# A change to a kernel

A Trainium2 kernel in Tile for eight cores. Each change is traced through the code before it is run; then its result is given, and at the end why.

## The inputs

From the reference program:

~~~python
kernel_name = 'mk_xattn_ffn_d2_seqx_r4_a006cb'
~~~

The reference program's inputs, by name, type and shape, before any split over the cores:

~~~text
x: bfloat16 [4, 512, 512]
ctx_1024: bfloat16 [4, 512, 256]
fside_BxSx2_0: bfloat16 [4, 512, 2]
L0_xattn_Wq: bfloat16 [128, 256]
L0_xattn_bq: bfloat16 [128]
L0_xattn_Wk: bfloat16 [128, 256]
L0_xattn_bk: bfloat16 [128]
L0_ffn_gate_w: bfloat16 [8, 512]
L0_ffn_gate_proj: bfloat16 [8, 352, 512]
L0_ffn_up_proj: bfloat16 [8, 352, 512]
L0_ffn_down_proj: bfloat16 [8, 512, 352]
L1_xattn_Wq: bfloat16 [512, 512]
L1_xattn_Wkv: bfloat16 [256, 1024]
L1_xattn_Wout: bfloat16 [512, 512]
L1_xattn_bout: bfloat16 [512]
L1_ffn_Wg: bfloat16 [1408, 512]
L1_ffn_Wu: bfloat16 [1408, 512]
L1_ffn_Wd: bfloat16 [512, 1408]
L1_ffn_Wr: bfloat16 [8, 512]
L1_ffn_Ag: bfloat16 [8, 16, 512]
L1_ffn_Bg: bfloat16 [8, 1408, 16]
L1_ffn_Au: bfloat16 [8, 16, 512]
L1_ffn_Bu: bfloat16 [8, 1408, 16]
L1_ffn_Ad: bfloat16 [8, 16, 1408]
L1_ffn_Bd: bfloat16 [8, 512, 16]
~~~

## The kernel

This version passes the check below. Parts that the changes do not touch are left out, as marked.

~~~python
import numpy as np
import concourse.bass as bass
from concourse import mybir
BF = mybir.dt.bfloat16
FH = mybir.dt.float16
F32 = mybir.dt.float32
U32 = mybir.dt.uint32
A = mybir.AluOpType
AF = mybir.ActivationFunctionType
X = mybir.AxisListType.X
EPS = 1e-5
CORES = [list(range(8))]
FO = (0, 128, 224)
def input_shard_spec():
    return {
        "x": (("core_a", "core_b"), "hbm", None),
        "ctx_1024": (("core_a", "core_b"), None, None),
        "fside_BxSx2_0": (("core_a", "core_b"), None, None),
    }
def _const_table():
    f = 10000.0 ** (-np.arange(4, dtype=np.float64) / 4)
    fk = np.tile(np.concatenate([f, f]), (128, 1))
    iota8 = np.tile(np.arange(8), (128, 1))
    rows = (np.arange(128) >= 32).astype(np.float32)[:, None]
    return np.concatenate([fk, iota8, rows, np.eye(128)], axis=1).astype(np.float32)
def _slot_table():
    slots = np.tile(np.arange(128) - 1000.0, (128, 1))
    before = np.triu(np.ones((128, 128)), 1)
    return np.concatenate([slots, before], axis=1).astype(np.float16)
def kernel(tc, ins, outs):
    nc = tc.nc
    V, S, G, T, D = nc.vector, nc.scalar, nc.gpsimd, nc.tensor, nc.sync
    from contextlib import ExitStack
    es = ExitStack()
    with es:
        cst = es.enter_context(tc.sbuf_pool(name="cst", bufs=1))
        wrk = es.enter_context(tc.sbuf_pool(name="wrk", bufs=2))
# ... lines 38 to 40 left out
        def ct(shape, dt, name):
            return cst.tile(shape, dt, name=name)
        PB = {"s": 3, "gu": 2, "acc": 1, "aacc": 1, "av": 1}
        def bank(tag, name, shape=None, dt=F32):
            return ps.tile(shape or [128, 512], dt, name=name, tag=tag, bufs=PB[tag])
        RB = {"pe": 6, "rp": 2, "l12": 2, "l3": 2, "l4": 2}
        def r1k(name, tag, dt=FH, shape=None):
            return wrk.tile(shape or [128, 512], dt, name=name, tag=tag, bufs=RB[tag])
        TB = {"lT12": 4, "lT3": 2, "lT4": 4}
        ET = mybir.EngineType
        xt = [ct([128, 512], BF, f"xt{t}") for t in range(2)]
        tab = ct([128, 145], F32, "tab")
        bqk = ct([128, 2], BF, "bqk")
# ... lines 54 to 60 left out
        slots, before = tab2[:, 0:128], tab2[:, 128:256]
# ... lines 62 to 70 left out
        S.dma_start(out=bqk[:, 1:2], in_=ins["L0_xattn_bk"].rearrange("(p o) -> p o", o=1))
        S.dma_start(out=xt[0][:], in_=ins["x"][0, 0:128, :])
        S.dma_start(out=xt[1][:], in_=ins["x"][0, 128:256, :])
        S.dma_start(out=tab[:], in_=tab_d[:, :])
        S.dma_start(out=tab2[:], in_=tab2_d[:, :])
# ... lines 76 to 87 left out
        iota8 = tab[:, 8:16]
        rowm = tab[:, 16:17]
        identF = tab[:, 17:145]
        rw = ct([16, 512], BF, "rw")
        wkv = wrk.tile([128, 2, 1024], BF, name="wkv", tag="wkvo", bufs=1)
# ... lines 93 to 101 left out
        bnat = [
            cst.tile([128, 8, 176], BF, name="bgn"),
            cst.tile([128, 8, 176], BF, name="bun"),
            cst.tile([128, 8, 64], BF, name="bdn"),
        ]
        for c in range(4):
            r = slice(c * 704, (c + 1) * 704)
            q = slice(c * 1024, (c + 1) * 1024)
            gT.append(w0w.tile([128, 4, 704], BF, name=f"gT{c}"))
            uT.append(w0w.tile([128, 4, 704], BF, name=f"uT{c}"))
            d01.append(w0w.tile([128, 2, 1024], BF, name=f"d01_{c}"))
            d2.append(w0w.tile([128, 1, 1024], BF, name=f"d2_{c}"))
# ... lines 114 to 132 left out
        def rope_angles():
            V.tensor_tensor(
                out=ang[:, 1].rearrange("p j (c h) -> p j c h", c=2),
                in0=pos[:].unsqueeze(3).to_broadcast([128, 6, 2, 4]),
                in1=fk[:].unsqueeze(1).to_broadcast([128, 6, 2, 4]),
                op=A.mult,
            )
            V.tensor_scalar_add(ang[:, 0], ang[:, 1], float(np.pi / 2))
            MAGIC = 12582912.0
            V.tensor_scalar(
                out=kk1[:], in0=ang[:], scalar1=float(1 / (2 * np.pi)), scalar2=MAGIC, op0=A.mult, op1=A.add
            )
            V.tensor_scalar(
                out=kk1[:], in0=kk1[:], scalar1=MAGIC, scalar2=float(-2 * np.pi), op0=A.subtract, op1=A.mult
            )
            V.tensor_tensor(out=kk1[:], in0=kk1[:], in1=ang[:], op=A.add)
        def rope_tables():
            S.activation(out=sc[:], in_=kk1[:], func=AF.Sin)
            G.tensor_copy(C16[:], sc[:, 0].unsqueeze(3).to_broadcast([128, 6, 8, 2]))
            G.tensor_scalar(out=nS8[:], in0=sc[:, 1], scalar1=-1.0, scalar2=None, op0=A.mult)
        def ln_sums(src, nm):
            st = wrk.tile([128, 6], F32, name="st_" + nm, tag="st_" + nm, bufs=1)
            V.bn_stats(out=st[:], in_=src)
            return st
        def ln_stats(src, nm, st=None):
            st = st or ln_sums(src, nm)
            mv = wrk.tile([128, 2], F32, name="mv_" + nm, tag="mv_" + nm, bufs=1)
            ve = wrk.tile([128, 1], F32, name="ve_" + nm, tag="ve_" + nm, bufs=1)
            rs = wrk.tile([128, 1], F32, name="rs_" + nm, tag="rs_" + nm, bufs=1)
            V.bn_aggr(out=mv[:], in_=st[:])
            V.tensor_scalar_add(ve[:], mv[:, 1:2], EPS)
            G.tensor_tensor(out=rs[:], in0=ve[:], in1=mhalf[:], op=A.pow)
            return mv, rs
        def ln_apply(src, dst, stats):
            mv, rs = stats
            V.tensor_scalar(out=dst, in0=src, scalar1=mv[:, 0:1], scalar2=rs[:], op0=A.subtract, op1=A.mult)
        def layernorm(src, dst, nm):
            ln_apply(src, dst, ln_stats(src, nm))
        def top2(lg, nm):
            t8 = wrk.tile([128, 8], F32, name="t8" + nm, tag="t8" + nm[0])
            ix = wrk.tile([128, 8], U32, name="ix" + nm, tag="ix" + nm[0])
            ixf = wrk.tile([128, 2], F32, name="ixf" + nm, tag="ixf" + nm[0])
            oh = wrk.tile([128, 2, 8], F32, name="oh" + nm, tag="oh" + nm[0])
            V.max(out=t8[:], in_=lg)
            V.max_index(out=ix[:], in_max=t8[:], in_values=lg)
            V.tensor_copy(ixf[:], ix[:, 0:2])
            for s in range(2):
                V.tensor_scalar(out=oh[:, s, :], in0=iota8, scalar1=ixf[:, s : s + 1], scalar2=None, op0=A.is_equal)
            return t8, oh
        def transposed(src, nm, tag, eng, ltag):
            p = bank(tag, "tp" + nm, [128, 4, 128], FH)
            for k in range(4):
                T.transpose(p[:, k, :], src[:, k * 128 : (k + 1) * 128], identH[:])
            dst = wrk.tile([128, 4, 128], FH, name="lT" + nm, tag=ltag, bufs=TB[ltag])
            if eng is S:
                S.copy(dst[:], p[:])
            else:
                V.tensor_copy(dst[:], p[:])
            return dst
        gates = {}
        def gate_act(pg, F, tanh, key):
            g = gates[key] = wrk.tile([128, 2, 128], FH, name="ga", tag="ga", bufs=6)
            S.activation(
                out=g[:, 0:F], in_=pg[:, 0, 0:F], func=AF.Tanh if tanh else AF.Silu, scale=0.5 if tanh else 1.0
            )
        def gate_mul(pg, F, tanh, key):
            g = gates.pop(key)
            if tanh:
                V.scalar_tensor_tensor(
                    out=g[:, 0:F], in0=g[:, 0:F], scalar=1.0, in1=pg[:, 0, 0:F], op0=A.add, op1=A.mult
                )
            return g
        xr = [ct([128, 512], F32, f"xr{t}") for t in range(2)]
        l2T = []
        TANH = {(1, 0): False, (1, 1): False}
        CAP = 128
        marks, keys, tws = [], [], []
        selT = ct([128, 2, 8, 128], FH, "selT")
        flag0 = ct([1, 1], U32, "flag0")
        def select(kh, t, e4):
            es_ = slice(4 * e4, 4 * e4 + 4)
            V.tensor_tensor(
                out=selb[:, 0, t, es_],
                in0=slots.unsqueeze(1).to_broadcast([128, 4, 128]),
                in1=kh[:, es_].unsqueeze(2).to_broadcast([128, 4, 128]),
                op=A.is_equal,
            )
        def route0(t):
            p = bank("gu", "rt", [128, 8])
            for k in range(4):
                T.matmul(p[:], lhsT=l2T[t][:, k, :], rhs=rwT[:, k, 0:8], start=k == 0, stop=k == 3)
            yield
            lg = wrk.tile([128, 8], F32, name="lg", tag="lg")
            V.tensor_copy(lg[:], p[:])
            t8, oh = top2(lg[:], f"r{t}")
            m = wrk.tile([128, 8], FH, name="m", tag="m")
            marks.append(m)
            V.tensor_tensor(out=m[:], in0=oh[:, 0, :], in1=oh[:, 1, :], op=A.add)
            yield
            p = bank("gu", "sl", [128, 8])
            T.matmul(p[:], lhsT=before, rhs=m[:], start=True, stop=t == 0)
            if t:
                T.matmul(p[:], lhsT=one[:].to_broadcast([128, 128]), rhs=marks[0][:], start=False, stop=True)
                pc = bank("gu", "cn", [1, 8])
                for i in range(2):
                    T.matmul(pc[:], lhsT=one[:], rhs=marks[i][:], start=i == 0, stop=i == 1)
            yield
            kf = wrk.tile([128, 8], F32, name="kf", tag="kf")
            kh = wrk.tile([128, 8], FH, name="kh", tag="kh")
            keys.append(kf)
            V.scalar_tensor_tensor(out=kh[:], in0=m[:], scalar=-1000.0, in1=p[:], op0=A.mult, op1=A.add)
            select(kh, t, 0)
            yield
            select(kh, t, 1)
            if t:
                cmax = wrk.tile([1, 1], F32, name="cmax", tag="cmax")
                V.tensor_reduce(out=cmax[:], in_=pc[:], axis=X, op=A.max)
                V.tensor_scalar(out=flag0[:], in0=cmax[:], scalar1=float(CAP), scalar2=None, op0=A.is_gt)
            yield
            V.tensor_copy(kf[:], kh[:])
            w2 = wrk.tile([128, 2], F32, name="w2", tag="w2")
            ee = wrk.tile([128, 1], F32, name="ee", tag="ee")
            V.tensor_tensor(out=ee[:], in0=t8[:, 0:1], in1=t8[:, 1:2], op=A.subtract)
            S.activation(out=ee[:], in_=ee[:], func=AF.Tanh, scale=0.5)
            yield
            for k, sg in ((0, 0.5), (1, -0.5)):
                V.tensor_scalar(out=w2[:, k : k + 1], in0=ee[:], scalar1=sg, scalar2=0.5, op0=A.mult, op1=A.add)
            tw = wrk.tile([128, 8], F32, name="tw", tag="tw")
            twh = wrk.tile([128, 8], FH, name="twh", tag="twh")
            tws.append(tw)
            V.tensor_scalar(out=tw[:], in0=oh[:, 0, :], scalar1=w2[:, 0:1], scalar2=None, op0=A.mult)
            V.scalar_tensor_tensor(out=tw[:], in0=oh[:, 1, :], scalar=w2[:, 1:2], in1=tw[:], op0=A.mult, op1=A.add)
            V.tensor_copy(twh[:], tw[:])
            G.tensor_tensor(
                out=selb[:, 1, t],
                in0=selb[:, 0, t],
                in1=twh[:].unsqueeze(2).to_broadcast([128, 8, 128]),
                op=A.mult,
            )
            yield
        def slots_T(t):
            p = bank("gu", "selp", [128, 8, 128], FH)
            for e in range(8):
                T.transpose(p[:, e, :], selb[:, 1, t, e, :], identH[:])
            (S.copy if t else V.tensor_copy)(selT[:, t], p[:])
        def dispatch(e4):
            for d in range(4):
                p = bank("s" if d < 3 else "gu", "xg")
                for t in range(2):
                    T.matmul(
                        p[:],
                        lhsT=l2[t][:, d * 128 : (d + 1) * 128],
                        rhs=selb[:, 0, t, 4 * e4 : 4 * e4 + 4, :].rearrange("p e s -> p (e s)"),
                        start=t == 0,
                        stop=t == 1,
                    )
                (S.copy if d % 2 else V.tensor_copy)(
                    xg[:, 4 * e4 : 4 * e4 + 4, d, :], p[:].rearrange("p (e s) -> p e s", e=4)
                )
                yield
        def overflow():
            f = nc.values_load(flag0[0:1, 0:1], engines=(ET.PE, ET.DVE, ET.Activation))
            with tc.If(f > 0):
                for e in range(8):
                    sl = r1k("osl", "pe", FH, [128, 2, 2, 128])
                    for t in range(2):
                        k2 = wrk.tile([128, 1], F32, name="k2", tag="k2")
                        V.tensor_scalar_add(k2[:], keys[t][:, e : e + 1], -float(CAP))
                        V.tensor_scalar(out=sl[:, 0, t], in0=slots, scalar1=k2[:], scalar2=None, op0=A.is_equal)
                        V.tensor_scalar(
                            out=sl[:, 1, t], in0=sl[:, 0, t], scalar1=tws[t][:, e : e + 1], scalar2=None, op0=A.mult
                        )
                    p = bank("s", "ox", [128, 4, 128])
                    for d in range(4):
                        for t in range(2):
                            T.matmul(
                                p[:, d, :],
                                lhsT=l2[t][:, d * 128 : (d + 1) * 128],
                                rhs=sl[:, 0, t],
                                start=t == 0,
                                stop=t == 1,
                            )
                    xe = r1k("oxe", "pe", FH, [128, 4, 128])
                    V.tensor_copy(xe[:], p[:])
                    p = bank("s", "oT", [128, 2, 128], FH)
                    for t in range(2):
                        T.transpose(p[:, t, :], sl[:, 1, t], identH[:])
                    slT = r1k("oslT", "pe", FH, [128, 2, 128])
                    V.tensor_copy(slT[:], p[:])
                    y = bank("gu", "oy")
                    for c in range(3):
                        f0 = (e % 2) * 352 + FO[c]
                        pg = bank("s", "ogu", [128, 2, 128])
                        for gi, w in ((0, gT), (1, uT)):
                            for d in range(4):
                                T.matmul(
                                    pg[:, gi, :],
                                    lhsT=w[e // 2][:, d, f0 : f0 + 128],
                                    rhs=xe[:, d, :],
                                    start=d == 0,
                                    stop=d == 3,
                                )
                        g = wrk.tile([128, 2, 128], FH, name="ga", tag="ga", bufs=6)
                        S.activation(out=g[:, 0], in_=pg[:, 0], func=AF.Silu)
                        h = wrk.tile([128, 2, 128], BF, name="hw", tag="hw", bufs=4)
                        V.scalar_tensor_tensor(
                            out=h[:, 0], in0=pg[:, 1], scalar=rowm if c == 2 else 1.0, in1=g[:, 0], op0=A.mult, op1=A.mult
                        )
                        T.matmul(y[:], lhsT=h[:, 0], rhs=down_w(e, c), start=c == 0, stop=c == 2)
                    ye = r1k("oye", "pe", BF)
                    V.tensor_copy(ye[:], y[:])
                    for t in range(2):
                        y = bank("gu", "oo")
                        T.matmul(y[:], lhsT=slT[:, t], rhs=ye[:], start=True, stop=True)
                        V.tensor_tensor(out=xr[t][:], in0=y[:], in1=xr[t][:], op=A.add)
        Kx = ct([128, 8, 512], FH, "Kx")
        Vx = ct([128, 4, 32, 17], BF, "Vx")
        Qz = []
        krx = [ct([128, 32, 32], FH, f"krx{j}") for j in range(2)]
        qrx = [ct([128, 32, 32], FH, f"qrx{t}") for t in range(2)]
        def rope_steps(p, j, dst):
            ra = r1k("ra", "rp")
            rb = r1k("rb", "rp")
            V.tensor_tensor(
                out=ra[:].rearrange("p (h d) -> p h d", h=32),
                in0=p[:].rearrange("p (h d) -> p h d", h=32),
                in1=C16[:, j].rearrange("p a b -> p (a b)").unsqueeze(1).to_broadcast([128, 32, 16]),
                op=A.mult,
            )
            yield
            pv = p[:].rearrange("p (h d two) -> p h d two", h=32, two=2)
            rv = rb[:].rearrange("p (h d two) -> p h d two", h=32, two=2)
            for o, s in ((0, nS8[:, j]), (1, S8[:, j])):
                V.tensor_tensor(
                    out=rv[:, :, :, o], in0=pv[:, :, :, 1 - o], in1=s.unsqueeze(1).to_broadcast([128, 32, 8]), op=A.mult
                )
            yield
            V.tensor_tensor(
                out=dst[:, :, 0:16],
                in0=ra[:].rearrange("p (h d) -> p h d", h=32),
                in1=rb[:].rearrange("p (h d) -> p h d", h=32),
                op=A.add,
            )
            yield
        LIMIT = 200.0
        kn = ct([128, 4, 32], BF, "kn")
        knm = ct([128, 1], BF, "knm")
        kmax = ct([1, 1], F32, "kmax")
        def norms(src, dst, square=True):
            if square:
                sq = r1k("sq", "rp", BF, [128, 32, 16])
                G.tensor_tensor(out=sq[:], in0=src[:, :, 0:16], in1=src[:, :, 0:16], op=A.mult)
            else:
                sq = src
            for w in (8, 4, 2):
                G.tensor_tensor(out=sq[:, :, 0:w], in0=sq[:, :, 0:w], in1=sq[:, :, w : 2 * w], op=A.add)
            G.tensor_tensor(out=dst, in0=sq[:, :, 0], in1=sq[:, :, 1], op=A.add)
        def top_norm(col, out, tag):
            p = bank(tag, "tn", [1, 128])
            T.matmul(p[:], lhsT=col, rhs=identB[:], start=True, stop=True)
            V.tensor_reduce(out=out, in_=p[:], axis=X, op=A.max)
        unsafe = {}
        def check(t, qs, tag):
            qn = wrk.tile([128, 1], BF, name="qn", tag="qn")
            qmax = wrk.tile([1, 1], F32, name="qmax", tag="qmax")
            V.tensor_reduce(out=qn[:], in_=qs[:], axis=X, op=A.max)
            yield
            top_norm(qn[:], qmax[:], tag)
            flag = unsafe[t] = wrk.tile([1, 1], U32, name="flag", tag="flag")
            V.tensor_scalar(
                out=flag[:], in0=qmax[:], scalar1=kmax[:], scalar2=LIMIT * LIMIT, op0=A.mult, op1=A.is_ge
            )
        def place_queries(t, tag, split=False):
# ... lines 406 to 411 left out
            for gh in range(2):
                for i in range(4):
                    r = slice(32 * i, 32 * i + 32)
                    gs = slice(gh * 4, gh * 4 + 4)
                    if split and gh:
                        S.copy(Qz[t][r, gs, i, :], ps_[gh][r])
                    else:
                        V.tensor_copy(Qz[t][r, gs, i, :], ps_[gh][r])
                    if not split and i % 2:
                        yield
        def shift_queries(t, tag):
            f = nc.values_load(unsafe[t][0:1, 0:1], engines=(ET.PE, ET.DVE))
            with tc.If(f > 0):
                for g in range(8):
                    for i in range(4):
# ... lines 427 to 429 left out
                        mx = wrk.tile([128, 1], F32, name="mx", tag="mx", bufs=4)
# ... lines 431 to 434 left out
                for _ in place_queries(t, tag):
                    pass
        def clear_keys():
            G.memset(Vx[:, :, :, 16:17], 1.0)
            for j in range(2):
                G.memset(krx[j][:, :, 17:32], 0.0)
                G.memset(krx[j][:, :, 16:17], 256.0)
        def clear_queries(t):
            Qz.append(wrk.tile([128, 8, 4, 128], FH, name=f"Qz{t}", tag=f"qz{t}", bufs=1))
            for g in range(8):
                tc.keep_in_program_order(G.memset(Qz[t][:, g], 0.0))
        def vals(j, tag="av"):
            p = bank(tag, "vv")
            for c in range(2):
                T.matmul(
                    p[:],
                    lhsT=ctxT[:, c, j * 128 : (j + 1) * 128],
                    rhs=wkv[:, c, 512:1024],
                    start=c == 0,
                    stop=c == 1,
                )
            S.copy(Vx[:, j, :, 0:16], p[:].rearrange("p (h d) -> p h d", h=32))
        kps = {}
        def keys_mm(j):
            p = kps[j] = bank("av" if j else "aacc", "kk")
            for c in range(2):
                T.matmul(
                    p[:],
                    lhsT=ctxT[:, c, j * 128 : (j + 1) * 128],
                    rhs=wkv[:, c, 0:512],
                    start=c == 0,
                    stop=c == 1,
                )
        def keys_t(j):
            p = bank("av" if j else "aacc", "kxp", [128, 8, 128], FH)
            for g in range(8):
                T.transpose(
                    p[:, g, :], krx[j % 2][:, 4 * g : 4 * g + 4, :].rearrange("p h u -> p (h u)"), identH[:]
                )
            S.copy(Kx[:, :, j * 128 : (j + 1) * 128], p[:])
# ... lines 475 to 478 left out
        NA = (11, 11, 4)
        def sort(n_):
            if True:
                src, na = bnat[n_], NA[n_]
                srts[n_] = wrk.tile([128, 11, 128], BF, name="srt", tag="srt", bufs=2)
                tc.keep_in_program_order(
                    G.tensor_copy(
                        srts[n_][:, 0:na, :].rearrange("p a (e r) -> p a e r", e=8),
                        src[:].rearrange("p e (a r) -> p a e r", a=na),
                    )
                )
# ... lines 490 to 505 left out
        for e in range(0, 8, 2):
            GROUPS0 += [[(e, 0), (e, 1)], [(e + 1, 0), (e + 1, 1)], [(e, 2), (e + 1, 2)]]
        def down_w(e, c):
            q, o = e // 2, (e % 2) * 512
            return d01[q][:, c, o : o + 512] if c < 2 else d2[q][:, 0, o : o + 512]
        ct0 = []
        def ffn0():
            N = len(GROUPS0)
            pgs, hws, ys, yes, outb = {}, {}, {}, {}, []
            for k in range(N + 4):
                if k < N:
                    pg = pgs[k] = bank("s", "gu0", [128, 2, 2, 128])
                    for gi, w in ((0, gT), (1, uT)):
                        for fi, (e, c) in enumerate(GROUPS0[k]):
                            f0 = (e % 2) * 352 + FO[c]
                            for d in range(4):
                                T.matmul(
                                    pg[:, gi, fi, :],
                                    lhsT=w[e // 2][:, d, f0 : f0 + 128],
                                    rhs=xg[:, e, d, :],
                                    start=d == 0,
                                    stop=d == 3,
                                )
                        if gi == 1:
                            gate_act(pg, 2, False, ("f0", k))
                        yield
                if 1 <= k <= N:
                    i = k - 1
                    sg = gate_mul(pgs[i], 2, False, ("f0", i))
                    hws[i] = wrk.tile([128, 2, 128], BF, name="hw", tag="hw", bufs=4)
                    V.scalar_tensor_tensor(
                        out=hws[i][:],
                        in0=pgs[i][:, 1],
                        scalar=rowm if GROUPS0[i][0][1] == 2 else 1.0,
                        in1=sg[:],
                        op0=A.mult,
                        op1=A.mult,
                    )
                if 3 <= k < N + 3:
                    i = k - 3
                    for fi, (e, c) in enumerate(GROUPS0[i]):
                        if c == 0:
                            ys[e] = bank("gu", "yo")
                        T.matmul(ys[e][:], lhsT=hws[i][:, fi, :], rhs=down_w(e, c), start=c == 0, stop=c == 2)
                        if c == 2:
                            yes[e] = wrk.tile([128, 512], BF, name="ye", tag="ye", bufs=3)
                            (S.copy if e % 2 else V.tensor_copy)(yes[e][:], ys[e][:])
                if k >= 4 and GROUPS0[k - 4][0][1] == 2:
                    if not outb:
                        outb += [bank("acc", "out0"), bank("aacc", "out1")]
                    for t in range(2):
                        for e, _ in GROUPS0[k - 4]:
                            T.matmul(
                                outb[t][:], lhsT=selT[:, t, e, :], rhs=yes[e][:], start=e == 0, stop=e == 7
                            )
                yield
            V.tensor_tensor(out=xr[0][:], in0=outb[0][:], in1=xr[0][:], op=A.add)
            ct0.append(ln_stats(xr[0][:], "c0"))
            V.tensor_tensor(out=xr[1][:], in0=outb[1][:], in1=xr[1][:], op=A.add)
        ans = {}
        def att_prep(t, prep):
            l3 = r1k(f"l3_{t}", "l3")
            if t:
                st = ln_stats(xr[t][:], f"c{t}")
                for _ in range(6):
                    yield
            else:
                st = ct0[0]
                keep_warm(4, "acc")
                yield
                yield
            ln_apply(xr[t][:], l3[:], st)
            if t == 0:
                V.tensor_reduce(out=knm[:], in_=kn[:].rearrange("p j h -> p (j h)"), axis=X, op=A.max)
# ... lines 580 to 585 left out
            if t == 0:
                top_norm(knm[:], kmax[:], "av")
                keep_warm(2, "acc")
            l3T = wrk.tile([128, 4, 128], FH, name=f"lTc{t}", tag="lT3", bufs=2)
            V.tensor_copy(l3T[:], p[:])
# ... lines 591 to 596 left out
            if t == 0:
                keep_warm(6, "acc")
            yield
            yield
            rope = rope_steps(p, 4 + t, qrx[t])
            next(rope)
            yield
            next(rope)
            qs = wrk.tile([128, 32], BF, name="qs", tag="qs")
            if t == 0:
                sq = r1k("sq", "pe", BF, [128, 32, 16])
                S.activation(out=sq[:], in_=p[:].rearrange("p (h d) -> p h d", h=32), func=AF.Square)
                norms(sq, qs[:], square=False)
# ... lines 610 to 622 left out
        def att_units():
            pes, avs = {}, {}
            def values(n):
                t, u = n // 32, n % 32
                g, j = u // 4, u % 4
                if u == 0:
                    ans[t] = r1k(f"an{t}", "l3")
                anv = ans[t][:].rearrange("p (h d) -> p h d", h=32)
                if u % 16 == 0:
                    avs[g // 4] = bank("av", f"av{t}", [128, 16, 17])
                av, pe = avs[g // 4], pes.pop(n)
                for i in range(4):
                    h = 4 * g + i
                    T.matmul(
                        av[:, h % 16, :],
                        lhsT=pe[:, i * 128 : (i + 1) * 128],
                        rhs=Vx[:, j, h, :],
                        start=(h % 16 == 0 and j == 0),
# ... lines 641 to 643 left out
                if u % 16 == 15:
                    gh = u // 16
                    rd = wrk.tile([128, 16], F32, name="rd", tag="rd")
                    V.reciprocal(out=rd[:], in_=av[:, :, 16])
                    V.tensor_tensor(
                        out=anv[:, gh * 16 : gh * 16 + 16, :],
                        in0=av[:, :, 0:16],
                        in1=rd[:].unsqueeze(2).to_broadcast([128, 16, 16]),
                        op=A.mult,
                    )
            for n in range(64):
# ... lines 655 to 663 left out
                )
                pes[n] = r1k("pe", "pe", BF)
                S.activation(out=pes[n][:], in_=p[:], func=AF.Exp, scale=0.25)
                if n >= 2:
# ... lines 668 to 672 left out
        def att_end(t, tag):
# ... lines 674 to 679 left out
            anT = wrk.tile([128, 4, 128], FH, name=f"lTn{t}", tag="lT3", bufs=2)
            (S.copy if t else V.tensor_copy)(anT[:], p[:])
            yield
            p = bank(tag, "po")
# ... lines 684 to 691 left out
        def ffn1_prep(t, prep):
            l4 = r1k(f"l4_{t}", "l4")
            st = ln_stats(xr[t][:], f"d{t}")
            for _ in range(5):
                yield
            ln_apply(xr[t][:], l4[:], st)
            yield
            p = bank(prep, f"tpd{t}", [128, 4, 128], FH)
# ... lines 700 to 702 left out
            l4T = l4Ts[t] = wrk.tile([128, 4, 128], FH, name=f"lTd{t}", tag="lT4", bufs=4)
            (S.copy if t else V.tensor_copy)(l4T[:], p[:])
            yield
        def ffn1_route(t, prep):
            l4T = l4Ts[t]
            p = bank(prep, "rt1", [128, 8])
            for k in range(4):
                T.matmul(p[:], lhsT=l4T[:, k, :], rhs=rwT[:, k, 8:16], start=k == 0, stop=k == 3)
            yield
            lg = wrk.tile([128, 8], F32, name="lg1", tag="lg1")
            V.tensor_copy(lg[:], p[:])
            nm = wrk.tile([128, 1], F32, name="nm", tag="nm")
            ex = wrk.tile([128, 8], F32, name="ex", tag="ex")
            sx = wrk.tile([128, 1], F32, name="sx", tag="sx")
            pr = wrk.tile([128, 2], F32, name="pr", tag="pr")
            mk = wrk.tile([128, 4, 8], FH, name="mk", tag="mk")
            t8, oh = top2(lg[:], f"s{t}")
            V.tensor_scalar_mul(nm[:], t8[:, 0:1], -1.0 if TANH[1, t] else -0.5)
            V.tensor_copy(mk[:, 0, :], oh[:, 0, :])
            V.tensor_tensor(out=mk[:, 1, :], in0=oh[:, 1, :], in1=oh[:, 0, :], op=A.subtract)
            yield
            yield
            yield
            mx16 = r1k("mx16", "l4", shape=[128, 4, 8, 16])
            V.tensor_copy(mx16[:, 0:2], mk[:, 0:2].unsqueeze(3).to_broadcast([128, 2, 8, 16]))
            yield
# ... lines 729 to 733 left out
            mT = mTs[t] = wrk.tile([128, 4, 128], FH, name="mT", tag="lT4", bufs=4)
            V.tensor_copy(mT[:, 0:2], p[:, 0:2])
            xa = xas[t] = wrk.tile([128, 2, 2, 128], FH, name="xa", tag="xa")
            px = bank(prep, "xap", [128, 2, 128]) if prep != "aacc" else bank("acc", "xap", [128, 2, 128])
            for gi, w in ((0, agT), (1, auT)):
                for d in range(4):
# ... lines 740 to 755 left out
            else:
# ... lines 757 to 759 left out
                e2 = wrk.tile([128, 8], F32, name="e2", tag="e2")
# ... lines 761 to 781 left out
        def ffn1(t, tags, ob, acct, aacct, lag, ntanh):
            l4T = l4Ts[t]
            N = len(GROUPS1)
            gus, hbs, hss = {}, {}, {}
            accs = []
            def open_acc():
                accs.append(bank(acct, f"acc1_{t}"))
                accs.append(bank(aacct, f"aacc{t}", [128, 2, 128]))
            def base(g):
                fs = GROUPS1[g]
                pg = gus[g] = bank(tags[g % len(tags)], "gu1", [128, 2, 2, 128])
                first = True
                for gi, w in ((0, WgT), (1, WuT)):
                    for fi, f in enumerate(fs):
                        for d in range(4):
                            T.matmul(
                                pg[:, gi, fi, :],
                                lhsT=w[:, d, f * 128 : (f + 1) * 128],
                                rhs=l4T[:, d, :],
# ... lines 801 to 805 left out
                hbs[g] = wrk.tile([128, 2, 128], BF, name="hb", tag="hb", bufs=6)
                hss[g] = wrk.tile([128, 2, 2, 128], BF, name="hs", tag="hs", bufs=6)
                gate_act(pg, len(fs), g < ntanh, ("f1", t, g, 0))
            def lora(g, s):
                xa = xas[t]
# ... lines 811 to 821 left out
            def mul(g, k):
                F = len(GROUPS1[g])
                tanh = k == 0 and g < ntanh
                a = gate_mul(gus[g], F, tanh, ("f1", t, g, k))
                dst = hbs[g][:, 0:F] if k == 0 else hss[g][:, 0:F, k - 1, :]
                V.scalar_tensor_tensor(
                    out=dst,
                    in0=a[:, 0:F],
                    scalar=2.0 if ntanh and not tanh else 1.0,
                    in1=gus[g][:, 1, 0:F],
                    op0=A.mult,
# ... lines 833 to 855 left out
            if lag == 1:
                for g in range(N + 2):
# ... lines 858 to 873 left out
                    yield
            else:
                for g in range(N + 5):
                    if ok(g):
# ... lines 878 to 892 left out
                    yield
            acc, aacc = accs
            dm = wrk.tile([128, 2, 128], BF, name="dm", tag="dm")
            V.tensor_tensor(out=dm[:], in0=aacc[:], in1=mTs[t][:, 2:4, :], op=A.mult)
            yield
            for s in range(2):
                T.matmul(acc[:], lhsT=dm[:, s, :], rhs=bdT[:], start=False, stop=s == 1, skip_group_check=True)
            yield
            w = 512 // len(ob)
            for i, o in enumerate(ob):
                cs = slice(i * w, i * w + w)
                V.scalar_tensor_tensor(
                    out=o[:], in0=acc[:, cs], scalar=0.5 if ntanh else 1.0, in1=xr[t][:, cs], op0=A.mult, op1=A.add
                )
        wz = ct([128, 128], BF, "wz")
        def keep_warm(n, tag):
            p = bank(tag, "wz")
            for _ in range(n):
                T.matmul(
                    p[:].rearrange("p (a b) -> p a b", a=4),
                    lhsT=wz[:],
                    rhs=wz[:].unsqueeze(1).to_broadcast([128, 4, 128]),
                    start=True,
                    stop=True,
                )
        def warmer(ns, tag):
            for n in ns:
                if n:
                    keep_warm(n, tag)
                yield
        def run(*gens, until=None, steps=10**6, unit=10**6):
            live = [[g, n, 0] for g, n in gens]
            for _ in range(steps):
                if not live or done[0] >= unit:
                    return
                k = min(live, key=lambda v: (v[2] + 1) / v[1])
                try:
                    next(k[0])
                    k[2] += 1
                except StopIteration:
# ... lines 933 to 935 left out
        def chain(*gs):
            for g in gs:
                yield from g
        WgT = WuT = agT = auT = WdT = adT = every = wout = None
        def late_out():
            nonlocal wout
            wout = wrk.tile([128, 4, 512], BF, name="wout", tag="wkvo", bufs=1)
            D.dma_start(out=wout[:], in_=ins["L1_xattn_Wout"].rearrange("(k p) n -> p k n", p=128))
        def late_weights():
# ... lines 945 to 947 left out
            WgT = late.tile([128, 4, 1408], BF, name="WgT")
            WuT = late.tile([128, 4, 1408], BF, name="WuT")
            agT = late.tile([128, 4, 128], BF, name="agT")
            auT = late.tile([128, 4, 128], BF, name="auT")
            WdT = late.tile([128, 11, 512], BF, name="WdT")
            adT = late.tile([128, 11, 128], BF, name="adT")
            every = [
                [late.tile([128, 8, 512 // n], BF, name=f"every{t}{i}") for i in range(n)] for t, n in enumerate((1, 2))
# ... lines 956 to 962 left out
        def gather(t):
            n = len(ob[t])
            with tc.collective(replica_groups=CORES, shared_outs=[e[:] for e in every[t]], sems=n) as cc:
                for e, o, sem in zip(every[t], ob[t], cc.sems):
                    cc.remote_dma_broadcast_einops(e[:], o[:], remote_sem=sem, repeat="R p f -> S p R f")
                for e, sem in zip(every[t], cc.sems):
                    cc.wait_inc(sem, 16, acquire=[e[:]])
            with tc.If(nc.sync.partition_id() == 0):
                rows = outs[0].rearrange("b (h t p) (n d) -> t n p (b h) d", h=2, t=2, n=n)
                for i, e in enumerate(every[t]):
                    D.dma_start(out=rows[t, i], in_=e[:])
        ob = [[ct([128, 512 // n], BF, f"ob{t}{i}") for i in range(n)] for t, n in enumerate((1, 2))]
        l1T = []
        attT = ct([128, 4, 512], FH, "attT")
        rwT = ct([128, 4, 16], BF, "rwT")
        bqkf = ct([128, 2], F32, "bqkf")
        qT = ct([128, 512], FH, "qT")
        kT = ct([128, 512], FH, "kT")
        with tc.manual_schedule(engines={ET.PE, ET.Activation, ET.DVE}):
            clear_keys()
            V.memset(wz[:], 0.0)
            keep_warm(8, "av")
            V.tensor_copy(bqkf[:], bqk[:])
            sa = [ln_stats(xt[0][:], "a0")]
            l1 = [r1k(f"l1_{t}", "l12") for t in range(2)]
            for w, b, dst in ((wk0, 1, kT), (wq0, 0, qT)):
                p = bank("gu", "qk")
                for c in range(2):
                    T.matmul(p[:], lhsT=w[:, c, :], rhs=ctxT[:, c, :], start=c == 0, stop=c == 1)
                if b == 0:
                    for cs in (slice(0, 128), slice(128, 512)):
                        V.tensor_scalar(out=dst[:, cs], in0=p[:, cs], scalar1=bqkf[:, 0:1], scalar2=None, op0=A.add)
                else:
                    S.activation(out=dst[:], in_=p[:], func=AF.Identity, bias=bqkf[:, 1:2], scale=1.0)
            V.tensor_copy(identH[:], identF)
            ln_apply(xt[0][:], l1[0][:], sa[0])
            V.tensor_copy(identB[:], identF)
            P0, dg, sums, mxs = [], [], [], []
            def energy(i, tag="s"):
                p = bank(tag, "en")
                T.matmul(p[:], lhsT=qT[:, i * 128 : (i + 1) * 128], rhs=kT[:], start=True, stop=True)
                mx = wrk.tile([128, 1], F32, name="mx", tag="mx", bufs=4)
                V.tensor_reduce(out=mx[:], in_=p[:], axis=X, op=A.max, negate=True)
                P0.append(r1k(f"P0_{i}", "pe"))
                sums.append(wrk.tile([128, 1], F32, name="ss", tag="ss", bufs=4))
                S.activation(out=P0[i][:], in_=p[:], func=AF.Exp, bias=mx[:], scale=1.0, accum_out=sums[i][:])
            def diag(i):
                V.reciprocal(out=sums[i][:], in_=sums[i][:])
                dg.append(ct([128, 128], FH, f"dg{i}"))
                V.tensor_scalar(out=dg[i][:], in0=identH[:], scalar1=sums[i][:], scalar2=None, op0=A.mult)
            keep_warm(3, "aacc")
            energy(0)
            energy(1)
            energy(2)
            st1 = ln_sums(xt[1][:], "a1")
            energy(3, "av")
            l1T.append(transposed(l1[0], "a0", "gu", S, "lT12"))
            keys_mm(0)
            diag(0)
            sa.append(ln_stats(xt[1][:], "a1", st1))
            vals(0, "acc")
            diag(1)
            pr_ = bank("gu", "rwp", [128, 4, 16], BF)
            for k in range(4):
                T.transpose(pr_[:, k, :], rw[:, k * 128 : (k + 1) * 128], identB[0:16, 0:16])
            diag(2)
            ln_apply(xt[1][:], l1[1][:], sa[1])
            diag(3)
            for j in range(4):
                if j == 1:
                    V.tensor_copy(rwT[:], pr_[:])
                p = bank("s", "at")
                for i in range(4):
                    T.matmul(
                        p[:, i * 128 : (i + 1) * 128],
                        lhsT=P0[i][:, j * 128 : (j + 1) * 128],
                        rhs=dg[i][:],
                        start=True,
                        stop=True,
                    )
                if j == 0:
                    S.copy(attT[:, j, :], p[:])
                elif j == 2:
                    S.copy(attT[:, j, :], p[:])
                else:
                    V.tensor_copy(attT[:, j, :], p[:])
            l1T.append(transposed(l1[1], "a1", "gu", S, "lT12"))
            keep_warm(2, "av")
            xm = []
            for t in range(2):
                xm.append(bank("acc" if t == 0 else "gu", "xm"))
                for j in range(4):
                    T.matmul(xm[t][:], lhsT=l1T[t][:, j, :], rhs=attT[:, j, :], start=j == 0, stop=j == 3)
            S.activation(out=warm[:], in_=mhalf[:], func=AF.Silu)
            vals(1, "s")
            vals(2, "s")
            l2 = [r1k(f"l2_{t}", "l12") for t in range(2)]
            V.tensor_tensor(out=xr[0][:], in0=xm[0][:], in1=xt[0][:], op=A.add)
            sb0 = ln_stats(xr[0][:], "b0")
            V.tensor_tensor(out=xr[1][:], in0=xm[1][:], in1=xt[1][:], op=A.add)
            ln_apply(xr[0][:], l2[0][:], sb0)
            l2T.append(transposed(l2[0], "b0", "gu", S, "lT12"))
            selb = wrk.tile([128, 2, 2, 8, 128], FH, name="selb", tag="qz0", bufs=1)
            xg = wrk.tile([128, 8, 4, 128], FH, name="xg", tag="qz1", bufs=1)
            r0, r1 = route0(0), route0(1)
            next(r0)
            sb1 = ln_stats(xr[1][:], "b1")
            vals(3, "s")
            keys_mm(1)
            keep_warm(2, "s")
            next(r0)
            ln_apply(xr[1][:], l2[1][:], sb1)
            next(r0)
            l2T.append(transposed(l2[1], "b1", "gu", S, "lT12"))
            next(r1)
            keep_warm(5, "s")
            next(r0)
            next(r1)
            next(r1)
            next(r1)
            g0 = dispatch(0)
            next(g0)
            next(g0)
            next(r0)
            next(g0)
            next(r1)
            for _ in g0:
                pass
            rope_angles()
            rope_tables()
            for _ in range(2):
                for r in (r0, r1):
                    next(r, None)
            overflow()
            for _ in dispatch(1):
                pass
            for t in range(2):
                G.memset(qrx[t][:, :, 16:32], 0.0)
            f0 = ffn0()
            for _ in range(4):
                next(f0)
            slots_T(0)
            slots_T(1)
            clear_queries(0)
            def rest():
                for j in range(4):
                    yield from rope_steps(kps[j], j, krx[j % 2])
                    norms(krx[j % 2], kn[:, j])
                    yield
                    yield
                    keys_t(j)
                    yield
                    yield
                    if 1 <= j < 3:
                        keys_mm(j + 1)
                        yield
            rk = rest()
            run((f0, 36), (rk, 34), until=rk)
            late_out()
            sort(0)
            sort(1)
            for _ in f0:
                pass
            clear_queries(1)
            late_weights()
            S.activation(out=warm[:], in_=mhalf[:], func=AF.Exp)
            p0, lb = att_prep(0, "s"), lora_b()
            run((p0, 25), (lb, 16), until=p0)
            shift_queries(0, "s")
            ua = att_units()
            p1 = att_prep(1, "gu")
            run((ua, 20), (p1, 26), (lb, 20), until=p1)
            run((ua, 2), (lb, 2), unit=22)
            shift_queries(1, "gu")
            run((ua, 2), (lb, 2), unit=34)
            for _ in lb:
                pass
            e0 = chain(att_end(0, "gu"), ffn1_prep(0, "aacc"))
            run((ua, 14), (e0, 15), until=e0)
            r0 = ffn1_route(0, "aacc")
            f10 = ffn1(0, ["gu", "gu", "s", "s", "s"], ob[0], "acc", "aacc", 2, 2)
            run((ua, 16), (r0, 16), (f10, 6), until=ua)
            for _ in r0:
                pass
            e1 = chain(att_end(1, "av"), ffn1_prep(1, "av"))
            run((e1, 17), (f10, 12), (warmer((0, 1, 1), "acc"), 17), until=e1)
            f11 = ffn1(1, ["gu", "s", "s", "s", "gu", "gu"], ob[1], "acc", "aacc", 2, 0)
            r1 = ffn1_route(1, "av")
            run((r1, 20), (f10, 14), steps=12)
            run((r1, 12), (f10, 9), (f11, 7), until=f10)
            gather(0)
            run((r1, 10), (f11, 9), until=r1)
            for _ in f11:
                pass
        gather(1)
~~~

## The check

Each version is built for the chip and then run in the instruction-level simulator with its race detector on. The run must end, and the outputs must be finite and agree with the reference within bounds. A version can fail by a data race, a semaphore race, a deadlock, NaN or inf, wrong values, a read of memory that it has not written, or a refusal by the build. The simulator fills memory that was never written with NaN and refuses most reads of bytes that still belong to an earlier tile. Tile gives a tile its slot at its first write; tiles of one tag take their slots in the order in which the code first writes them, while other ready work may be reordered; a deadlock over slots is found when the kernel is built.

## Change 1, to the kernel above

~~~diff
--- before.py
+++ after.py
@@ -277,7 +277,7 @@
             (S.copy if t else V.tensor_copy)(selT[:, t], p[:])
         def dispatch(e4):
             for d in range(4):
-                p = bank("s" if d < 3 else "gu", "xg")
+                p = bank("gu" if e4 or d == 3 else "s", "xg")
                 for t in range(2):
                     T.matmul(
                         p[:],
@@ -302,7 +302,7 @@
                         V.tensor_scalar(
                             out=sl[:, 1, t], in0=sl[:, 0, t], scalar1=tws[t][:, e : e + 1], scalar2=None, op0=A.mult
                         )
-                    p = bank("s", "ox", [128, 4, 128])
+                    p = bank("gu", "ox", [128, 4, 128])
                     for d in range(4):
                         for t in range(2):
                             T.matmul(
@@ -314,15 +314,15 @@
                             )
                     xe = r1k("oxe", "pe", FH, [128, 4, 128])
                     V.tensor_copy(xe[:], p[:])
-                    p = bank("s", "oT", [128, 2, 128], FH)
+                    p = bank("gu", "oT", [128, 2, 128], FH)
                     for t in range(2):
                         T.transpose(p[:, t, :], sl[:, 1, t], identH[:])
                     slT = r1k("oslT", "pe", FH, [128, 2, 128])
                     V.tensor_copy(slT[:], p[:])
-                    y = bank("gu", "oy")
+                    y = bank("acc", "oy")
                     for c in range(3):
                         f0 = (e % 2) * 352 + FO[c]
-                        pg = bank("s", "ogu", [128, 2, 128])
+                        pg = bank("gu", "ogu", [128, 2, 128])
                         for gi, w in ((0, gT), (1, uT)):
                             for d in range(4):
                                 T.matmul(
@@ -1014,23 +1014,23 @@
             energy(0)
             energy(1)
             energy(2)
-            st1 = ln_sums(xt[1][:], "a1")
             energy(3, "av")
             l1T.append(transposed(l1[0], "a0", "gu", S, "lT12"))
             keys_mm(0)
             diag(0)
-            sa.append(ln_stats(xt[1][:], "a1", st1))
+            st1 = ln_sums(xt[1][:], "a1")
             vals(0, "acc")
             diag(1)
             pr_ = bank("gu", "rwp", [128, 4, 16], BF)
             for k in range(4):
                 T.transpose(pr_[:, k, :], rw[:, k * 128 : (k + 1) * 128], identB[0:16, 0:16])
             diag(2)
-            ln_apply(xt[1][:], l1[1][:], sa[1])
             diag(3)
+            sa.append(ln_stats(xt[1][:], "a1", st1))
+            V.tensor_copy(rwT[:], pr_[:])
             for j in range(4):
                 if j == 1:
-                    V.tensor_copy(rwT[:], pr_[:])
+                    ln_apply(xt[1][:], l1[1][:], sa[1])
                 p = bank("s", "at")
                 for i in range(4):
                     T.matmul(
@@ -1047,7 +1047,6 @@
                 else:
                     V.tensor_copy(attT[:, j, :], p[:])
             l1T.append(transposed(l1[1], "a1", "gu", S, "lT12"))
-            keep_warm(2, "av")
             xm = []
             for t in range(2):
                 xm.append(bank("acc" if t == 0 else "gu", "xm"))
@@ -1088,20 +1087,27 @@
             next(r1)
             for _ in g0:
                 pass
+            f0, g1 = ffn0(), dispatch(1)
+            next(f0)
+            next(f0)
+            for i in range(4):
+                next(g1)
+                next(f0)
             rope_angles()
             rope_tables()
             for _ in range(2):
                 for r in (r0, r1):
                     next(r, None)
+            next(f0)
+            next(f0)
             overflow()
-            for _ in dispatch(1):
-                pass
             for t in range(2):
                 G.memset(qrx[t][:, :, 16:32], 0.0)
-            f0 = ffn0()
-            for _ in range(4):
-                next(f0)
+            next(f0)
+            next(f0)
             slots_T(0)
+            next(f0)
+            next(f0)
             slots_T(1)
             clear_queries(0)
             def rest():
~~~

### Trace

1. Hunks in the diff's order.
- `dispatch`: PSUM tag of `xg` is now `gu` for every d when e4=1.
- `overflow`: `ox`, `oT` and `ogu` move from tag `s` to `gu`; `oy` moves from `gu` to `acc`.
- Prologue: `ln_sums(xt[1])`, `ln_stats(... st1)`, `ln_apply(... l1[1])` and the `rwT` copy change place on VectorE.
- `keep_warm(2, "av")` before `xm` is removed.
- `ffn0` starts before `dispatch(1)`. It gets 2 steps, 4 interleaved with g1, 2 before `overflow`, 2 before `slots_T(0)` and 2 before `slots_T(1)`: 12 in all, against 4 before. The tags involved include `s`, `gu`, `ga`, `hw`, `ye`, `acc` and `aacc`.

2. Prologue names. Does `sa[1]` exist before its read? `sa.append(ln_stats(xt[1][:], "a1", st1))` stands after `diag(3)`, and `ln_apply(... sa[1])` runs at j=1 of the loop after it. `st1` is written after `diag(0)`, before that append. `transposed(l1[1], ...)` follows the loop. Tag `l12` is still first written in the order l1[0], l1[1], l2[0], l2[1]. `V.tensor_copy(rwT[:], pr_[:])` follows the four transposes into `pr_`, and its first reader is `route0`, much later. All reads come after their writes.

3. The removed `keep_warm` wrote a scratch bank nobody reads. Tag `av` then goes from `energy(3, "av")`, which VectorE and ScalarE read, to `keys_mm(1)`. No wait that other data depended on goes with it.

4. Is `selb` ready for `dispatch(1)`? By r0's fifth `next` it has run `select(kh, 0, 1)`. r1's fifth `next`, just before g0's last trip, runs `select(kh, 1, 1)` and writes `flag0`. g1 reads experts 4..7 of both t after this. g1 has four yields and gets four `next` calls, so d=0..3 are all emitted and no StopIteration is raised.

5. Which steps of `ffn0` are these? For k<12 there are three yields: gi=0, gi=1 with `gate_act`, and the end of the trip. Steps 1-2 are the k=0 matmuls, 3 is an empty end, 4-5 are k=1, and 6 is the multiply of group 0. Steps 7-8 are k=2, 9 multiplies group 1, and 10-11 are k=3. Step 12 multiplies group 2 and runs the down matmuls of group 0. The `xg` reads are e=0, e=1, e=0/1, then e=2. All lie in the half written by `dispatch(0)`, so none precedes its copy.

6. Bank tags around g1. `s` has 3 slots: g0's d=0,1,2, then pgs[0], pgs[1], pgs[2], each behind a copy or multiply already issued. g1's four tiles rotate through 2 `gu` slots, each copied out at once by VectorE or ScalarE. Earlier `gu` users `sl` and `cn` were read in r1's fourth and fifth steps. No circular wait forms.

7. At `overflow` pgs[1] and pgs[2] are live in `s`, since their multiplies come at steps 9 and 12. Would the block starve? It no longer uses `s`. Its `gu` tiles `ox`, `oT`, three `ogu` and two `oo` are consumed one after another by `V.tensor_copy`, the gate pair or the add into `xr`. No outside `gu` tile is live, as ys[0] only opens at step 12. `oy` in `acc` spans the three c trips and is released by `V.tensor_copy(ye[:], y[:])`. xm[0] has left `acc`, and out0 enters it only at k=6. PSUM is still 3+2+1+1+1 = 8 banks.

8. SBUF tags in the same block. `ga` has 6 slots, with two live across the If (groups 1, 2). `hw` has 4, with hws[0] live across it. Do the 24 inner tiles of each need those slots? Slots come from a free pool, so 4 and 3 remain, and every inner tile is consumed in its own trip. `gates` is not touched inside. `keys` and `tws` are filled by the sixth and seventh route steps, which the two-pass loop emits before `overflow()`.

9. ys[0] opens in `gu` at step 12, before `slots_T(1)`. Deadlock? selp(0) takes one slot and is copied by VectorE, ys[0] takes the other, and selp(1) takes the one that selp(0) frees. ScalarE copies selp(1), then ys[1] takes that slot at k=4. ys[0] closes at k=5 with group 2. Two slots suffice.

10. `selT` is first read at k=6, after both `slots_T`. `clear_queries(0)` takes tag `qz0` from `selb`, whose last readers are those transposes. `clear_queries(1)` takes `qz1` from `xg` only after f0 is drained.

11. Tag `aacc` is the sharp place: out1 is held until ffn0 ends, while kps[0] and the kxp of `keys_t(0)` need the single slot first. Does the lead of 12 steps reverse this? out1 opens in step 21, the 9th in `run((f0, 36), (rk, 34))`. `keys_t(0)` is rk's 6th step: three rope yields, the norms yield, one more, then it. `min` compares 9/36 = 0.25 with 6/34 = 0.176, so `keys_t(0)` and its ScalarE copy come earlier. Later kps and kxp use `av`, and `acc` is free for out0.

12. f0 has 40 yields, so 28 remain; its closing call is the 29th of the run, at 29/36 = 0.806. rk needs 28+2 = 30 yields, so f0 ends inside the run while rk still has work. Part of the handler is left out, but the printed `warmer` with three yields beside `until=e1` already exhausts early. After that `for _ in f0: pass` is an empty loop. `ct0` and both `xr` adds are emitted by then, before `att_prep`.

13. Do the down matmuls or gates read weights not yet written? gT, uT, d01 and d2 are created before. Their loads stand in left-out lines ahead; an earlier read just waits. The new PSUM operands belong to TensorE, VectorE and ScalarE, and GpSimd gets none.

14. Weighing: no certain fault was met. The riskiest new placement is the held `s`, `ga` and `hw` tiles across the If, together with out1 in `aacc`. The first is closed by `bank("gu", "ox", ...)` and `bank("acc", "oy")` with the spare slots, the second by the 0.176 against 0.25 ordering. What remains is the scheduler's treatment of tiles held across the block. The forecast is a pass.

Verdict before the run: it passes the check (chance of passing: 87 in 100).

### Result

The version deadlocked.

~~~text
concourse.bass_interp.DeadlockException: Deadlock detected!
Tile Qz0_1279 (needed by I-1280, InstMemset from kernel.py::445) is waiting for a slot of tag 'qz0' of pool 'wrk' (bufs=1); all of that tag's slots are held by selb_401.
Tile ga_658 (needed by I-622, BassTileConditionalBlock from kernel.py::295) is waiting for a slot of tag 'ga' (without tag= or offset=, a tile's tag is its name) of pool 'wrk' (bufs=6); only 2 of that tag's slots are held (by ga_556, ga_615), but this control-flow block can't start until as many are free as its body uses.
Tile wout_1625 (needed by I-1626, InstDMACopy from kernel.py::943) is waiting for a slot of tag 'wkvo' of pool 'wrk' (bufs=1); all of that tag's slots are held by wkv_140.
If the tiles on a line above must be live at the same time, raise bufs= for their tag or give some of them another tag.
Core 0, ins I-1234, InstTensorScalarPtr from kernel.py::536 deadlocked waiting for instruction I-622, BassTileConditionalBlock from kernel.py::295 to start in instruction I-1234
Core 0, ins I-1234, InstTensorScalarPtr from kernel.py::536 deadlocked waiting for instruction I-1221, InstTensorScalarPtr from kernel.py::338 to start in instruction I-1234
Core 0, ins I-1236, InstMatmult from kernel.py::522 deadlocked waiting for instruction I-622, BassTileConditionalBlock from kernel.py::295 to start in instruction I-1236
Core 0, ins I-1237, InstMatmult from kernel.py::522 deadlocked waiting for instruction I-1236, InstMatmult from kernel.py::522 to start in instruction I-1237
Core 0, ins I-1238, InstMatmult from kernel.py::522 deadlocked waiting for instruction I-1237, InstMatmult from kernel.py::522 to start in instruction I-1238
Core 0, ins I-1242, InstMatmult from kernel.py::522 deadlocked waiting for instr
~~~

## Trying a fix

The message says that the block at line 295 cannot start while ga_556 and ga_615 are held, although `ga` has six slots: the block reserves what its body uses. That body makes 24 `ga` tiles, so it needs all six. The change runs eight `next(f0)` before `overflow()`; the gates of groups 1 and 2 are then written, and their last readers come at steps 9 and 12, behind the block on VectorE. Each side waits for the other. `selb` and `wkv` are held as a consequence. The same slip exists for `hw`: 24 tiles want all four slots, while hws[0] lives until step 12. One cure is that the body stops using `ga` and `hw`, which are held across it. Tag `pe`, which the body already takes whole, offers room without new SBUF and keeps the early ffn0 steps.

~~~diff
--- before.py
+++ after.py
@@ -333,7 +333,7 @@
                                     stop=d == 3,
                                 )
-                        g = wrk.tile([128, 2, 128], FH, name="ga", tag="ga", bufs=6)
+                        g = r1k("oga", "pe", FH, [128, 2, 128])
                         S.activation(out=g[:, 0], in_=pg[:, 0], func=AF.Silu)
-                        h = wrk.tile([128, 2, 128], BF, name="hw", tag="hw", bufs=4)
+                        h = r1k("ohw", "pe", BF, [128, 2, 128])
                         V.scalar_tensor_tensor(
                             out=h[:, 0], in0=pg[:, 1], scalar=rowm if c == 2 else 1.0, in1=g[:, 0], op0=A.mult, op1=A.mult
~~~

The block then asks only for `pe`, `k2`, `gu` and `acc`, none of which has a tile live across it: the P0 tiles, the `xg` banks and xm[0] have had their last readers. Inside, oxe and oslT stay live with one gate and one product, within six slots, and the gate and the product need 512 of 1024 bytes each. SBUF does not grow. The left-out part of `run`, where f0 now ends first, is the main remaining risk. A pass is expected. Chance of passing: 88 in 100.

The patched version passed the check.

The pass confirms that the block can start once its gate and product tiles use `pe`, with eight `ffn0` steps still ahead of it. The patch cures the fault and adds no order between the block and `ffn0`. Inside the block, gates and products now share six slots with the other `pe` tiles. No run tested the `hw` line alone, and the patched version was not run on a chip.

## Why change 1 failed

A control-flow block starts only when as many slots of a tag are free as its body uses for the tiles it allocates. The build's message states this rule for `ga`. It shows that four free slots were too few for the body's 24 tiles; it does not print the number needed, so the figure of six in the try is an inference. A gate whose multiply is written after the block keeps its slot until the block has run, since VectorE follows the written order. Before the change, `overflow()` stood ahead of `f0 = ffn0()`, so no gate or product of `ffn0` was live there.

On a chip. The build stops while the instructions are being ordered, so no program exists and nothing reaches a chip.

The trace in hindsight. Step 8 found the right place and closed it wrongly: "Slots come from a free pool, so 4 and 3 remain, and every inner tile is consumed in its own trip." It assumed that the If body may start with some slots and recycle them as it runs. The slots that the body will use must be free before it starts, and a slot whose last use stands after the block on VectorE or TensorE, which the block also uses and which follow the written order here, cannot become free by then. Comparing 24 inner `ga` tiles over `bufs=6` with two live outside tiles, and 24 `hw` tiles over `bufs=4` with `hws[0]` live, would have raised the danger before the run.

Step 7 applied the right test to PSUM, finding no outside `gu` tile live, but step 8 did not apply it to SBUF. Step 14 named these held tiles as the risk and let the "spare slots" close it. The step counts of 5, 11 and 12 hold on recount.

To carry over. When work is moved ahead of a `tc.If` block, list for each tag the body allocates the outside tiles live at the block whose last use must come after it, as when that use is written later on an engine that the block uses and that follows the written order. The remaining slots must cover the slots that the build counts for the whole body, which can be more than its tiles need at one moment, since the block starts as one unit and cannot wait inside for those later uses.
